# A change to a kernel

A Trainium2 kernel in Tile for eight cores. Each change is traced through the code before it is run; then its result is given, and at the end why.

## The inputs

From the reference program:

~~~python
kernel_name = 'mk_adaln_d1_jaxref_r8_4a8789'
_drawn_inputs = setup_float32
def setup_float32(seed: int=0):
    np.random.seed(seed)
    _w = jnp.asarray
    def _L0_attn_setup():
        import jax, jax.numpy as jnp
        import numpy as np
        N_HEAD = 16
        key = jax.random.key(0)
        k1, k2, k3 = jax.random.split(key, 3)
        B, T, C = (4, 256, 256)
        x = jax.random.normal(k1, (B, T, C), dtype=jnp.float32)
        w_attn = jax.random.normal(k2, (C, 3 * C), dtype=jnp.float32) * (1.0 / np.sqrt(C))
        b_attn = jnp.zeros((3 * C,), dtype=jnp.float32)
        w_proj = jax.random.normal(k3, (C, C), dtype=jnp.float32) * (1.0 / np.sqrt(C))
        b_proj = jnp.zeros((C,), dtype=jnp.float32)
        return {'x': x, 'w_attn': w_attn, 'b_attn': b_attn, 'w_proj': w_proj, 'b_proj': b_proj}
    _L0_attn_in = _L0_attn_setup()
    def _L0_ffn_setup():
        import jax, jax.numpy as jnp
        import numpy as np
        GROUP_SIZE = 64
        def ternary_quant(w_fp32, g=GROUP_SIZE):
            w = w_fp32.astype(jnp.bfloat16)
            w_g = w.reshape(-1, g)
            scale = jnp.clip(jnp.mean(jnp.abs(w_g), axis=-1, keepdims=True), 1e-08, None)
            q = jnp.clip(jnp.round(w_g / scale), -1, 1)
            w_hat = (q * scale).reshape(w.shape)
            return w + jax.lax.stop_gradient(w_hat - w)
        def rms_norm(x):
            eps = jnp.finfo(x.dtype).eps.astype(jnp.float32)
            xf = x.astype(jnp.float32)
            inv = jax.lax.rsqrt(jnp.mean(xf * xf, axis=-1, keepdims=True) + eps)
            return (xf * inv).astype(x.dtype)
        key = jax.random.key(0)
        k1, k2, k3 = jax.random.split(key, 3)
        B, S, D = (2, 256, 256)
        H = 4 * D
        x = jax.random.normal(k1, (B, S, D), dtype=jnp.float32).astype(jnp.bfloat16)
        w_gate_up = jax.random.normal(k2, (2 * H, D), dtype=jnp.float32) * 0.02
        w_proj = jax.random.normal(k3, (D, H), dtype=jnp.float32) * 0.02
        return {'x': x, 'w_gate_up': w_gate_up, 'w_proj': w_proj}
    _L0_ffn_in = _L0_ffn_setup()
    _L0_c = _w((lambda *s: np.random.randn(*s).astype(np.float32) * 0.05)(4, 256))
    _L0_wmod = _w((lambda *s: np.random.randn(*s).astype(np.float32) * 0.05)(256, 6 * 256) * 256 ** (-0.5))
    _d = {'L0_attn_x': _L0_attn_in['x'], 'L0_attn_w_attn': _L0_attn_in['w_attn'], 'L0_attn_b_attn': _L0_attn_in['b_attn'], 'L0_attn_w_proj': _L0_attn_in['w_proj'], 'L0_attn_b_proj': _L0_attn_in['b_proj'], 'L0_ffn_w_gate_up': _L0_ffn_in['w_gate_up'], 'L0_ffn_w_proj': _L0_ffn_in['w_proj'], 'L0_c': _L0_c, 'L0_wmod': _L0_wmod}
    _x0 = _d['L0_attn_x']
    _d['L0_attn_x'] = jax.random.normal(jax.random.fold_in(jax.random.key(0), 1), (4, 256, 256), dtype=_x0.dtype)
    del _x0
    return _d
def setup_float32(seed=0):
    import zlib
    import numpy as np
    out = dict(_drawn_inputs(seed))
    spreads = {'L0_attn_b_attn': (0.0, 0.293), 'L0_attn_b_proj': (0.0, 0.303)}
    factors = {}
    for name, (base, spread) in spreads.items():
        noise = np.random.default_rng([zlib.crc32(name.encode()), seed]).standard_normal(out[name].shape)
        drawn = base * np.exp(spread * noise) if base else spread * noise
        out[name] = jnp.asarray(drawn.astype(out[name].dtype))
    for name, factor in factors.items():
        out[name] = (out[name] * factor).astype(out[name].dtype)
    return out
def setup_inputs():
    return {k: jnp.asarray(v).astype(jnp.bfloat16) for k, v in setup_float32(0).items()}
~~~

## The kernel

This version passes the check below.

~~~python
from contextlib import ExitStack
import numpy as np
import concourse.bass as bass
from concourse import mybir
BF = mybir.dt.bfloat16
F32 = mybir.dt.float32
ACT = mybir.ActivationFunctionType
ALU = mybir.AluOpType
AX = mybir.AxisListType
ET = mybir.EngineType
NEG = -1.0e30
MAGIC = 12582912.0
def input_shard_spec():
    b = ("core_a", "core_b")
    r = ("core_a", "core_b", "hbm")
    return {
        "L0_attn_x": (b, None, None),
        "L0_c": (b, None),
        "L0_ffn_w_gate_up": (r, None),
        "L0_ffn_w_proj": (None, r),
    }
def _consts():
    import ml_dtypes
    c = np.zeros((2, 128, 384), np.float32)
    k = np.arange(128)
    for h in range(2):
        tok = 2 * np.arange(64) + h
        m = np.where(k[None, :] <= tok[:, None], 0.0, NEG)
        c[h, :, 128:256] = np.concatenate([m, m])
        c[h, :, 256:384] = np.concatenate([m, m])
    return c.astype(ml_dtypes.bfloat16)
def kernel(tc, ins, outs):
    nc = tc.nc
    V, S, G, T, SP = nc.vector, nc.scalar, nc.gpsimd, nc.tensor, nc.sync
    cdram = nc.inline_tensor(_consts(), name="kconst")
    groups = [list(range(8))]
    with (
        tc.sbuf_pool(name="sb", bufs=1) as sb,
        tc.psum_pool(name="ps", bufs=1) as ps,
        ExitStack() as stack,
        tc.manual_schedule(engines={ET.PE, ET.Activation, ET.DVE, ET.Pool, ET.SP}),
    ):
        def bank(name, tag, shape=(128, 512), dt=F32):
            return ps.tile(list(shape), dt, name=name, tag=tag, bufs={"s1": 4, "s2": 3, "y": 1}[tag])
        LNEXP = "natural_log_exp_and_others"
        S.preload_act_table_set(LNEXP)
        xt = sb.tile([128, 2, 256], BF, name="xt")
        SP.dma_start(out=xt[:], in_=ins["L0_attn_x"][0].rearrange("(t p) n -> p t n", p=128))
        ct = sb.tile([128, 2], BF, name="ct")
        S.dma_start(out=ct[:], in_=ins["L0_c"][0, :].rearrange("(p k) -> p k", k=2))
        wmod = sb.tile([128, 2, 1536], BF, name="wmod")
        wm = ins["L0_wmod"].rearrange("(p k) n -> p k n", k=2)
        wa = sb.tile([128, 2, 768], BF, name="wa")
        wf = sb.tile([128, 768], BF, name="wf")
        SP.dma_start(
            out=wf[:, 0:512].rearrange("p (k n) -> p k n", k=2),
            in_=ins["L0_ffn_w_gate_up"].rearrange("(k p) n -> p k n", p=128),
        )
        S.dma_start(out=wmod[:, :, 0:512], in_=wm[:, :, 0:512])
        SP.dma_start(out=wa[:], in_=ins["L0_attn_w_attn"].rearrange("(k p) n -> p k n", p=128))
        ph = T.snap(T.partition_id() % 2)
        h = SP.snap(SP.partition_id() % 2)
        bz = sb.tile([128, 128], BF, name="bz")
        V.memset(bz[:], 0.0)
        S.dma_start(out=bz[0:6, :], in_=ins["L0_attn_b_attn"].rearrange("(a n) -> a n", a=6))
        S.dma_start(out=bz[6:8, :], in_=ins["L0_attn_b_proj"].rearrange("(a n) -> a n", a=2))
        SP.dma_start(
            out=wf[:, 512:768].rearrange("p (k n) -> p k n", k=2),
            in_=ins["L0_ffn_w_proj"].rearrange("(k p) n -> p k n", p=128),
        )
        cd = cdram[bass.ds(h, 1), :, :].rearrange("a p f -> p (a f)")
        kTx = [sb.tile([128, 2, 3, 128], BF, name="kTx%d" % p) for p in range(2)]
        for p in range(2):
            o = slice(64 - 64 * p, 128 - 64 * p)
            SP.dma_start(out=kTx[p][o].rearrange("p j t k -> p j (t k)"), in_=cd[o, :].unsqueeze(1).to_broadcast([64, 2, 384]))
        SP.dma_start(out=wmod[:, :, 512:1536], in_=wm[:, :, 512:1536])
        xo = sb.tile([128, 256], BF, name="xo")
        SP.dma_start(out=xo[:], in_=ins["L0_attn_x"][0].rearrange("(q h) n -> h q n", h=2)[bass.ds(h, 1)].rearrange("a q n -> q (a n)"))
        wp = sb.tile([128, 2, 256], BF, name="wp")
        SP.dma_start(out=wp[:], in_=ins["L0_attn_w_proj"].rearrange("(k p) n -> p k n", p=128))
        ones = sb.tile([128, 512], BF, name="ones")
        V.memset(ones[:], 1.0)
        vaug = sb.tile([128, 2, 16, 17], BF, name="vaug")
        V.memset(vaug[:], 1.0)
        eps1 = sb.tile([128, 1], F32, name="eps1")
        V.memset(eps1[:], 1e-5)
        eps2 = sb.tile([128, 1], F32, name="eps2")
        V.memset(eps2[:], float(np.finfo(np.float32).eps))
        ident = sb.tile([128, 128], BF, name="ident")
        G.memset(ident[:], 1.0)
        G.affine_select(out=ident[:], in_=ident[:], pattern=[[1, 128]], base=0, channel_multiplier=-1,
                        compare_op=ALU.is_equal, fill=0.0)
        hmx = [sb.tile([128, 4, 64], BF, name="hmx%d" % p) for p in range(2)]
        for p in range(2):
            a, o = slice(64 * p, 64 * p + 64), slice(64 - 64 * p, 128 - 64 * p)
            G.memset(hmx[p][:], 1.0)
            G.affine_select(out=hmx[p][a], in_=hmx[p][a], pattern=[[-16, 4], [0, 64]], base=0, channel_multiplier=1,
                            compare_op=ALU.is_ge, fill=0.0)
            G.affine_select(out=hmx[p][a], in_=hmx[p][a], pattern=[[16, 4], [0, 64]], base=15, channel_multiplier=-1,
                            compare_op=ALU.is_ge, fill=0.0)
            G.affine_select(out=hmx[p][o], in_=hmx[p][o], pattern=[[0, 4], [1, 64]], base=0, channel_multiplier=-1,
                            compare_op=ALU.is_equal, fill=0.0)
        qTx = [sb.tile([128, 2, 2, 64], BF, name="qTx%d" % p) for p in range(2)]
        for p in range(2):
            V.memset(qTx[p][:], 1.0)
        pT = sb.tile([128, 4, 4, 2, 2, 64], BF, name="pT")
        G.memset(pT[:, :, :, 1, 0, :], 0.0)
        wmine = sb.tile([128, 768], BF, name="wmine")
        wall = sb.tile([128, 8, 512], BF, name="wall")
        wlp = sb.tile([128, 8, 256], BF, name="wlp")
        cc = stack.enter_context(tc.collective(replica_groups=groups, shared_outs=[wall[:], wlp[:]], sems=2))
        warm = bank("warm", "y")
        def fill(n, w=128, bk=None):
            for _ in range(n):
                T.matmul((bk or warm)[:, 0:w], lhsT=ones[:, 0:128], rhs=ones[:, 0:w], start=True, stop=True)
        fill(5, 512)
        fill(1, 256)
        w3 = wf[:].rearrange("p (g n) -> p g n", n=64)
        asum = sb.tile([128, 12], F32, name="asum")
        scl = sb.tile([128, 12], BF, name="scl")
        rcp = sb.tile([128, 12], F32, name="rcp")
        u_ = sb.tile([128, 12, 64], BF, name="u_")
        qt = sb.tile([128, 12, 64], BF, name="qt")
        wq = sb.tile([128, 768], BF, name="wq")
        def quant_a(g0_, g1_):
            V.tensor_reduce(out=asum[:, g0_:g1_], in_=w3[:, g0_:g1_], axis=AX.X, op=ALU.add, apply_absolute_value=True)
        def quant_s(a, b):
            G.tensor_scalar(out=scl[:, a:b], in0=asum[:, a:b], scalar1=1.0 / 64, scalar2=1e-8, op0=ALU.mult, op1=ALU.max)
            G.tensor_scalar(out=rcp[:, a:b], in0=scl[:, a:b], scalar1=1.0 + 2.0 ** -20, scalar2=None, op0=ALU.mult)
        def quant_u(a, b):
            V.reciprocal(out=rcp[:, a:b], in_=rcp[:, a:b])
            G.tensor_tensor(out=u_[:, a:b], in0=w3[:, a:b], in1=rcp[:, a:b].unsqueeze(2).to_broadcast([128, b - a, 64]), op=ALU.mult)
        def quant_b1(a, b):
            V.tensor_scalar(out=u_[:, a:b], in0=u_[:, a:b], scalar1=1.0, scalar2=-1.0, op0=ALU.min, op1=ALU.max)
        def quant_b2(a, b):
            V.tensor_scalar(out=qt[:, a:b], in0=u_[:, a:b], scalar1=MAGIC, scalar2=-MAGIC, op0=ALU.add, op1=ALU.add)
        def quant_c(a, b):
            G.tensor_tensor(out=wq[:, a * 64:b * 64].rearrange("p (g n) -> p g n", n=64), in0=qt[:, a:b],
                            in1=scl[:, a:b].unsqueeze(2).to_broadcast([128, b - a, 64]), op=ALU.mult)
        hn = sb.tile([128, 2, 256], BF, name="hn")
        st = sb.tile([128, 2, 6], F32, name="st")
        mv = sb.tile([128, 2, 2], F32, name="mv")
        lv = sb.tile([128, 2], F32, name="lv")
        rs = sb.tile([128, 2], F32, name="rs")
        cc_ = sb.tile([128, 2], F32, name="cc_")
        sg_ = sb.tile([128, 3, 2], F32, name="sg_")
        sc = sb.tile([128, 2], BF, name="sc")
        V.bn_stats(out=st[:, 0, :], in_=xt[:, 0, :])
        V.tensor_scalar(out=cc_[:], in0=ct[:], scalar1=-80.0, scalar2=None, op0=ALU.max)
        V.bn_stats(out=st[:, 1, :], in_=xt[:, 1, :])
        for t in range(2):
            V.bn_aggr(out=mv[:, t, :], in_=st[:, t, :])
        S.activation(out=sg_[:, 0], in_=cc_[:], func=ACT.Exp, scale=-1.0)
        S.activation(out=sg_[:, 1], in_=sg_[:, 0], func=ACT.Ln, bias=1.0)
        S.activation(out=sg_[:, 2], in_=sg_[:, 1], func=ACT.Exp, scale=-1.0)
        S.activation(out=lv[:], in_=mv[:, :, 1], func=ACT.Ln, bias=eps1[:])
        S.activation(out=rs[:], in_=lv[:], func=ACT.Exp, scale=-0.5)
        V.tensor_tensor(out=sc[:], in0=sg_[:, 2], in1=ct[:], op=ALU.mult)
        quant_a(0, 4)
        for t in range(2):
            V.tensor_scalar(out=hn[:, t, :], in0=xt[:, t, :], scalar1=mv[:, t, 0:1], scalar2=rs[:, t:t + 1],
                            op0=ALU.subtract, op1=ALU.mult)
        def modcols(mps, which, col):
            for cb in range(2):
                for k in range(2):
                    o = which * 256 + cb * 128
                    T.matmul(mps[:, col + cb:col + cb + 1], lhsT=wmod[:, k, o:o + 128], rhs=sc[:, k:k + 1],
                             start=(k == 0), stop=(k == 1))
        mc = sb.tile([128, 12], F32, name="mc")
        mps = bank("mps", "s2", (128, 4))
        hT = sb.tile([128, 2, 256], BF, name="hT")
        tps = [bank("tp%d" % cb, "s2", (128, 256)) for cb in range(2)]
        bps = bank("bps", "s1", (128, 8))
        modcols(mps, 0, 0)
        modcols(mps, 1, 2)
        V.tensor_copy(out=mc[:, 0:2], in_=mps[:, 0:2])
        V.tensor_scalar(out=mc[:, 2:4], in0=mps[:, 2:4], scalar1=1.0, scalar2=None, op0=ALU.add)
        for t in range(2):
            for cb in range(2):
                T.matmul(tps[cb][:, t * 128:(t + 1) * 128], lhsT=hn[:, t, cb * 128:(cb + 1) * 128], rhs=ident[:],
                         start=(t == 0), stop=(t == 1))
        T.matmul(bps[:], lhsT=bz[:], rhs=ident[:, 0:8], start=True, stop=True)
        quant_a(4, 8)
        quant_s(0, 8)
        V.tensor_scalar(out=hT[:, 0, :], in0=tps[0][:], scalar1=mc[:, 2:3], scalar2=mc[:, 0:1], op0=ALU.mult, op1=ALU.add)
        S.activation(out=hT[:, 1, :], in_=tps[1][:], func=ACT.Identity, scale=mc[:, 3:4], bias=mc[:, 1:2])
        V.tensor_copy(out=mc[:, 4:12], in_=bps[:])
        bvc = sb.tile([128, 2], BF, name="bvc")
        qe = [sb.tile([128, 2, 2, 4, 64], BF, name="qe%d" % p) for p in range(2)]
        def qmm(out, J):
            for cb in range(2):
                T.matmul(out, lhsT=wa[:, cb, J * 128:(J + 1) * 128], rhs=hT[:, cb, bass.ds(ph, 128, 2)], start=(cb == 0), stop=(cb == 1))
        def kmm(out, J):
            for cb in range(2):
                T.matmul(out, lhsT=wa[:, cb, 256 + J * 128:256 + (J + 1) * 128], rhs=hT[:, cb, :], start=(cb == 0), stop=(cb == 1))
        def evac_q(u, src, e):
            J, p = u // 2, u % 2
            r = slice(64 * p, 64 * p + 64)
            out, in_, b = qTx[p][r, J].rearrange("p c q -> p (c q)"), src[r], mc[r, 4 + J:5 + J]
            if e is S:
                S.activation(out=out, in_=in_, func=ACT.Identity, bias=b)
            else:
                e.tensor_scalar(out=out, in0=in_, scalar1=b, scalar2=None, op0=ALU.add)
        def evac_k(u, src):
            J, p = u // 2, u % 2
            r = slice(64 * p, 64 * p + 64)
            S.activation(out=kTx[p][r, J, 0:2].rearrange("p t k -> p (t k)"), in_=src[r], func=ACT.Identity, bias=mc[r, 6 + J:7 + J])
            G.tensor_copy(out=kTx[p][r, J, 2], in_=kTx[p][r, J, 0])
        def expand(u, c0, c1, e):
            J, p, n = u // 2, u % 2, c1 - c0
            e.tensor_tensor(out=qe[p][:, J, c0:c1], in0=qTx[p][:, J, c0:c1].unsqueeze(2).to_broadcast([128, n, 4, 64]),
                            in1=hmx[p][:].unsqueeze(1).to_broadcast([128, n, 4, 64]), op=ALU.mult)
        qp0 = bank("qp0", "s1", (128, 128))
        kp0 = bank("kp0", "s1", (128, 256))
        qmm(qp0[:], 0)
        kmm(kp0[:], 0)
        qk1 = bank("qk1", "y", (128, 384))
        qmm(qk1[:, 0:128], 1)
        kmm(qk1[:, 128:384], 1)
        quant_a(8, 12)
        quant_s(8, 12)
        evac_q(0, qp0[:], V)
        evac_k(0, kp0[:])
        evac_q(1, qp0[:], S)
        expand(0, 1, 2, V)
        quant_u(0, 12)
        evac_k(1, kp0[:])
        expand(0, 0, 1, V)
        expand(1, 0, 2, V)
        evac_q(2, qk1[:, 0:128], S)
        evac_k(2, qk1[:, 128:384])
        vp = bank("vp", "s2", (128, 2, 256))
        def vmm(t):
            for cb in range(2):
                T.matmul(vp[:, t, :], lhsT=hT[:, cb, t * 128:(t + 1) * 128], rhs=wa[:, cb, 512:768], start=(cb == 0), stop=(cb == 1))
        vmm(0)
        vmm(1)
        nm = sb.tile([128, 4, 2, 2], BF, name="nm")
        def pass1(u, between=None):
            J, par = u // 2, u % 2
            hi = bank("hi%d" % u, "s1", (128, 2, 256))
            for p in range(2):
                T.matmul(hi[:, p, :], lhsT=qe[par][:, J, 1, 2 * p:2 * p + 2, :].rearrange("p a b -> p (a b)"),
                         rhs=kTx[par][:, J, 0:2, :].rearrange("p t k -> p (t k)"), start=(p == 0), stop=(p == 1))
            if between:
                between()
            lo = bank("lo%d" % u, "s1", (128, 2, 128))
            for p in range(2):
                T.matmul(lo[:, p, :], lhsT=qe[par][:, J, 0, 2 * p:2 * p + 2, :].rearrange("p a b -> p (a b)"),
                         rhs=kTx[par][:, J, 2, :], start=(p == 0), stop=(p == 1))
            def reduce(c):
                with nc.allow_low_precision(reason="row max rounded to bf16, used alike in numerator and denominator"):
                    V.tensor_reduce(out=nm[:, u, c, :], in_=(hi if c else lo)[:], axis=AX.X, op=ALU.max, negate=True)
            return reduce
        def pass2(u):
            J, par = u // 2, u % 2
            b1 = bank("b1%d" % u, "s2", (128, 4, 64))
            T.matmul(b1[:], lhsT=kTx[par][:, J, 1, :], rhs=qe[par][:, J, 1], start=True, stop=False)
            b0 = bank("b0%d" % u, "s2", (128, 2, 4, 64))
            T.matmul(b0[:, 1], lhsT=kTx[par][:, J, 0, :], rhs=qe[par][:, J, 1], start=True, stop=False)
            T.matmul(b0[:, 0], lhsT=kTx[par][:, J, 2, :], rhs=qe[par][:, J, 0], start=False, stop=False)
            def shift(out, c, p, stop):
                T.matmul(out[:, 2 * p:2 * p + 2, :], lhsT=nm[:, u, c, p:p + 1].to_broadcast([128, 128]), rhs=ident[:],
                         start=False, stop=stop)
            def finish():
                for p in range(2):
                    shift(b1, 1, p, p == 1)
                S.activation(out=pT[:, u, :, 1, 1, :], in_=b1[:], func=ACT.Exp, scale=0.25)
                for p in range(2):
                    shift(b0[:, 1], 1, p, False)
                for p in range(2):
                    shift(b0[:, 0], 0, p, p == 1)
                S.activation(out=pT[:, u, :, 0].rearrange("k i c q -> k c i q"), in_=b0[:], func=ACT.Exp, scale=0.25)
            return finish
        def pv(u, yp):
            for i in range(4):
                hd = 4 * u + i
                for t in range(2):
                    T.matmul(yp[:, hd % 8, :], lhsT=pT[:, u, i, t].rearrange("k c q -> k (c q)"), rhs=vaug[:, t, hd, :],
                             start=(t == 0), stop=(t == 1))
        def quant_t():
            wtp = bank("wtp", "s1", (128, 768), BF)
            for rb in range(2):
                for db in range(2):
                    T.transpose(wtp[:, db * 256 + rb * 128:db * 256 + (rb + 1) * 128],
                                wq[:, rb * 256 + db * 128:rb * 256 + (db + 1) * 128], ident[:])
            for cb in range(2):
                T.transpose(wtp[:, 512 + cb * 128:512 + (cb + 1) * 128], wq[:, 512 + cb * 128:512 + (cb + 1) * 128], ident[:])
            V.tensor_copy(out=wmine[:, 0:512], in_=wtp[:, 0:512])
            state["wtp"] = wtp
        def gather_w():
            for dst, src, sem in ((wall, wmine[:, 0:512], cc.sems[0]), (wlp, wmine[:, 512:768], cc.sems[1])):
                inc = cc.remote_dma_broadcast_einops(dst[:], src, remote_sem=sem, repeat="R p f -> S p R f")
                cc.wait_inc(sem, inc, acquire=[dst[:]])
            stack.close()
        mc2 = sb.tile([128, 4], F32, name="mc2")
        gm = sb.tile([128, 4], F32, name="gm")
        gs = sb.tile([128, 4], F32, name="gs")
        gc = sb.tile([128, 4], BF, name="gc")
        bpg = sb.tile([128, 2], BF, name="bpg")
        grow = sb.tile([128, 512], BF, name="grow")
        wpg = sb.tile([128, 2, 256], BF, name="wpg")
        state = {}
        def gates_alloc():
            state["mps2"] = bank("mps2", "s2", (128, 8))
        def gates_a():
            mps2 = state["mps2"]
            modcols(mps2, 3, 0)
            modcols(mps2, 4, 2)
            modcols(mps2, 2, 4)
            modcols(mps2, 5, 6)
        def gates_b(step):
            g = state["mps2"][:, 4:8]
            if step == 0:
                V.tensor_scalar(out=gs[:], in0=g, scalar1=0.0, scalar2=0.5, op0=ALU.is_ge, op1=ALU.subtract)
            elif step == 1:
                V.scalar_tensor_tensor(out=gm[:], in0=g, scalar=4.0, in1=gs[:], op0=ALU.mult, op1=ALU.mult)
            elif step == 2:
                V.scalar_tensor_tensor(out=gc[:], in0=gm[:], scalar=0.5, in1=gs[:], op0=ALU.max, op1=ALU.mult)
            else:
                G.tensor_tensor(out=bpg[:], in0=mc[:, 10:12], in1=gc[:, 0:2], op=ALU.mult)
        def gates_m():
            mps2 = state["mps2"]
            S.copy(out=bvc[:], in_=mc[:, 8:10])
            S.copy(out=mc2[:, 0:2], in_=mps2[:, 0:2])
            S.activation(out=mc2[:, 2:4], in_=mps2[:, 2:4], func=ACT.Identity, bias=1.0)
        def gates_c(g):
            if g == 0:
                state["gps"] = bank("gps", "s1")
            gps = state["gps"]
            for i in (2 * g, 2 * g + 1):
                T.matmul(gps[:, i * 128:(i + 1) * 128], lhsT=gc[:, i:i + 1].to_broadcast([128, 128]), rhs=ident[:],
                         start=True, stop=True)
        def gates_d(g):
            S.copy(out=grow[:, g * 256:g * 256 + 256], in_=state["gps"][:, g * 256:g * 256 + 256])
            if g == 0:
                G.tensor_tensor(out=wpg[:], in0=wp[:], in1=grow[:, 0:256].unsqueeze(1).to_broadcast([128, 2, 256]), op=ALU.mult)
        red = pass1(0)
        red(1)
        red(0)
        evac_q(3, qk1[:, 0:128], S)
        evac_k(3, qk1[:, 128:384])
        S.copy(out=vaug[:, :, :, 0:16], in_=vp[:].rearrange("p t (h d) -> p t h d", d=16))
        red = pass1(1, lambda: pass2(0)())
        expand(2, 0, 2, V)
        quant_b1(0, 12)
        red(1)
        quant_b2(0, 12)
        quant_c(0, 12)
        red(0)
        red = pass1(2)
        gates_alloc()
        gates_a()
        gates_b(0)
        expand(3, 0, 2, V)
        gates_b(1)
        red(1)
        gates_b(2)
        gates_b(3)
        red(0)
        pass2(1)()
        gates_m()
        ypa = bank("ypa", "y", (128, 8, 17))
        red = pass1(3)
        red(1)
        pv(0, ypa)
        quant_t()
        red(0)
        pass2(2)()
        V.tensor_copy(out=wmine[:, 512:768], in_=state["wtp"][:, 512:768])
        gather_w()
        gates_c(0)
        gates_d(0)
        pass2(3)()
        pv(1, ypa)
        yn = sb.tile([128, 256], BF, name="yn")
        yT = sb.tile([128, 2, 128], BF, name="yT")
        rc = sb.tile([128, 2, 8], F32, name="rc")
        def norm(half, yp):
            V.reciprocal(out=rc[:, half, :], in_=yp[:, :, 16])
            V.tensor_tensor(out=yn[:, half * 128:(half + 1) * 128].rearrange("p (h d) -> p h d", d=16), in0=yp[:, :, 0:16],
                            in1=rc[:, half, :].unsqueeze(2).to_broadcast([128, 8, 16]), op=ALU.mult)
        def ytrans(half):
            ytp = bank("ytp%d" % half, "s2", (128, 128), BF)
            T.transpose(ytp[:], yn[:, half * 128:(half + 1) * 128], ident[:])
            V.tensor_copy(out=yT[:, half], in_=ytp[:])
        wpb = sb.tile([128, 8, 256], BF, name="wpb")
        norm(0, ypa)
        ypb = bank("ypb", "s1", (128, 8, 17))
        gates_c(1)
        gates_d(1)
        for j in range(4):
            G.tensor_tensor(out=wpb[:, j, :], in0=wlp[:, j, :], in1=grow[:, 256:512], op=ALU.mult)
        pv(2, ypb)
        zp = bank("zp", "s1", (128, 256))
        T.matmul(zp[:], lhsT=ident[:], rhs=xo[:], start=True, stop=False)
        for cb in range(2):
            T.matmul(zp[:, cb * 128:(cb + 1) * 128], lhsT=bpg[:, cb:cb + 1].to_broadcast([128, 128]), rhs=ident[:], start=False, stop=False)
        pv(3, ypb)
        ytrans(0)
        T.matmul(zp[:], lhsT=yT[:, 0, :], rhs=wpg[:, 0, :], start=False, stop=False)
        norm(1, ypb)
        junk = bank("junk", "y")
        for cb in range(2):
            T.matmul(zp[:], lhsT=bvc[:, cb:cb + 1].to_broadcast([128, 128]), rhs=wpg[:, cb, :], start=False, stop=False)
        ytrans(1)
        fill(3, bk=junk)
        T.matmul(zp[:], lhsT=yT[:, 1, :], rhs=wpg[:, 1, :], start=False, stop=True)
        x1 = zp
        st2 = sb.tile([128, 6], F32, name="st2")
        mv2 = sb.tile([128, 2], F32, name="mv2")
        lv2 = sb.tile([128, 1], F32, name="lv2")
        rs2 = sb.tile([128, 1], F32, name="rs2")
        V.bn_stats(out=st2[:], in_=x1[:])
        V.bn_aggr(out=mv2[:], in_=st2[:])
        S.activation(out=lv2[:], in_=mv2[:, 1:2], func=ACT.Ln, bias=eps1[:])
        S.activation(out=rs2[:], in_=lv2[:], func=ACT.Exp, scale=-0.5)
        S.preload_act_table(ACT.Silu)
        x1s = sb.tile([128, 256], F32, name="x1s")
        h2 = sb.tile([128, 256], BF, name="h2")
        dg = sb.tile([128, 128], BF, name="dg")
        h2T = sb.tile([128, 2, 128], BF, name="h2T")
        fill(18, bk=junk)
        V.tensor_scalar(out=h2[:], in0=x1[:], scalar1=mv2[:, 0:1], scalar2=None, op0=ALU.subtract)
        V.tensor_scalar(out=dg[:], in0=ident[:], scalar1=rs2[:], scalar2=None, op0=ALU.mult)
        tp2 = [bank("tp2%d" % cb, "s2", (128, 128)) for cb in range(2)]
        for cb in range(2):
            T.matmul(tp2[cb][:], lhsT=h2[:, cb * 128:(cb + 1) * 128], rhs=dg[:], start=True, stop=True)
        for cb in range(2):
            V.tensor_scalar(out=h2T[:, cb, :], in0=tp2[cb][:], scalar1=mc2[:, 2 + cb:3 + cb], scalar2=mc2[:, cb:cb + 1],
                            op0=ALU.mult, op1=ALU.add)
        fill(6, bk=junk)
        wg = wall[:]
        def wcol(db, hid):
            r, o = hid // 256, hid % 256
            return wg[:, r, db * 256 + o:db * 256 + o + 128]
        fT = sb.tile([128, 8, 128], BF, name="fT")
        sg = sb.tile([128, 8, 128], BF, name="sg")
        chunks = [(0, 2), (2, 2), (4, 2), (6, 2)]
        V.tensor_tensor(out=wpb[:, 4:8, :], in0=wlp[:, 4:8, :],
                        in1=grow[:, 256:512].unsqueeze(1).to_broadcast([128, 4, 256]), op=ALU.mult)
        gps_ = [bank("gp%d" % i, "s2", (128, 2, 128)) for i in range(3)]
        gps_.append(None)
        ups_ = [None] * 4
        def gmm(ci, ten, base):
            for db in range(2):
                for j in range(2):
                    T.matmul(ten[:, j, :], lhsT=wcol(db, base + (2 * ci + j) * 128), rhs=h2T[:, db, :],
                             start=(db == 0 and j == 0), stop=(db == 1 and j == 1))
        def gate_act(ci):
            S.activation(out=sg[:, 2 * ci:2 * ci + 2, :], in_=gps_[ci][:], func=ACT.Silu)
        def upp_mul(ci):
            V.tensor_tensor(out=fT[:, 2 * ci:2 * ci + 2, :], in0=ups_[ci][:], in1=sg[:, 2 * ci:2 * ci + 2, :], op=ALU.mult)
        def gate(ci):
            if gps_[ci] is None:
                gps_[ci] = bank("gp%d" % ci, "s2", (128, 2, 128))
            gmm(ci, gps_[ci], 0)
            gate_act(ci)
        def upp(ci):
            ups_[ci] = bank("up%d" % ci, "s1", (128, 2, 128))
            gmm(ci, ups_[ci], 1024)
            upp_mul(ci)
        ups_[0] = bank("up0", "s1", (128, 2, 128))
        for db in range(2):
            for ten, base in ((gps_[0], 0), (ups_[0], 1024)):
                for j in range(2):
                    T.matmul(ten[:, j, :], lhsT=wcol(db, base + j * 128), rhs=h2T[:, db, :],
                             start=(db == 0 and j == 0), stop=(db == 1 and j == 1))
        gate_act(0)
        upp_mul(0)
        S.copy(out=x1s[:], in_=x1[:])
        gate(1)
        upp(1)
        gate(2)
        gate(3)
        S.preload_act_table_set(LNEXP)
        upp(2)
        upp(3)
        gram = bank("gram", "s2", (128, 128))
        fp = bank("fp", "s1", (128, 256))
        def gramm(js):
            for j in js:
                T.matmul(gram[:], lhsT=fT[:, j, :], rhs=fT[:, j, :], start=(j == 0), stop=(j == 7))
        def fpm(js):
            for j in js:
                T.matmul(fp[:], lhsT=fT[:, j, :], rhs=wpb[:, j, :], start=(j == 0), stop=(j == 7))
        gramm(range(0, 4))
        fpm(range(0, 2))
        gramm(range(4, 8))
        fpm(range(2, 8))
        gj = sb.tile([128, 128], F32, name="gj")
        ss = sb.tile([128, 1], F32, name="ss")
        V.scalar_tensor_tensor(out=gj[:], in0=gram[:], scalar=1.0 / 1024, in1=ident[:], op0=ALU.mult, op1=ALU.mult, accum_out=ss[:])
        li = sb.tile([128, 1], F32, name="li")
        ri = sb.tile([128, 1], F32, name="ri")
        S.activation(out=li[:], in_=ss[:], func=ACT.Ln, bias=eps2[:])
        S.activation(out=ri[:], in_=li[:], func=ACT.Exp, scale=-0.5)
        ot = sb.tile([128, 256], BF, name="ot")
        V.scalar_tensor_tensor(out=ot[:], in0=fp[:], scalar=ri[:], in1=x1s[:], op0=ALU.mult, op1=ALU.add)
        oall = sb.tile([128, 8, 256], BF, name="oall")
        ov = outs[0].rearrange("b (p h) c -> p b (h c)", h=2)
        with tc.collective(replica_groups=groups, shared_outs=[oall[:]], sems=2) as cc:
            for i, sem in enumerate(cc.sems):
                inc = cc.remote_dma_broadcast_einops(oall[64 * i:64 * i + 64], ot[64 * i:64 * i + 64], remote_sem=sem,
                                                     repeat="R p f -> S p R f")
                cc.wait_inc(sem, inc, acquire=[oall[64 * i:64 * i + 64]])
        for i, e in enumerate((SP, S)):
            e.dma_start(out=ov[64 * i:64 * i + 64], in_=oall[64 * i:64 * i + 64].rearrange("p (b h) c -> p b (h c)", h=2))
~~~

## The check

Each version is built for the chip and then run in the instruction-level simulator with its race detector on. The run must end, and the outputs must be finite and agree with the reference within bounds. A version can fail by a data race, a semaphore race, a deadlock, NaN or inf, wrong values, a read of memory that it has not written, or a refusal by the build. The simulator fills memory that was never written with NaN and refuses most reads of bytes that still belong to an earlier tile. Tile gives a tile its slot at its first write; tiles of one tag take their slots in the order in which the code first writes them, while other ready work may be reordered; a deadlock over slots is found when the kernel is built. The race detector takes semaphore waits and drains, with what follows from them, as order. Queue order serves between TensorE's matmuls and transposes, except in the row-tile case below; on another engine it does not order a compute instruction's write after an earlier compute instruction's read, whatever the distance. It also counts as data races, when nothing orders them, two engines on one PSUM bank and 32-partition quadrant, reads included; two matmuls from different row tiles of one tiling mode into one bank and quadrant; and two Pool instructions in which different Q7 cores both read or both write the same 16 partitions, the cores being counted from each operand's start partition. A wait on an engine's compute instruction covers its earlier compute instructions. Most reads of SBUF or PSUM bytes last written under another tensor's name are refused, padding included.

## Change 1, to the kernel above

~~~diff
--- before.py
+++ after.py
@@ -2,6 +2,7 @@
 import numpy as np
 import concourse.bass as bass
 from concourse import mybir
+from concourse.libnrt import PhysicalAddress, get_dma_mask_from_physical, logical_to_physical_core_id
 BF = mybir.dt.bfloat16
 F32 = mybir.dt.float32
 ACT = mybir.ActivationFunctionType
@@ -10,6 +11,7 @@
 ET = mybir.EngineType
 NEG = -1.0e30
 MAGIC = 12582912.0
+NODE = 128
 def input_shard_spec():
     b = ("core_a", "core_b")
     r = ("core_a", "core_b", "hbm")
@@ -499,10 +501,16 @@
         V.scalar_tensor_tensor(out=ot[:], in0=fp[:], scalar=ri[:], in1=x1s[:], op0=ALU.mult, op1=ALU.add)
         oall = sb.tile([128, 8, 256], BF, name="oall")
         ov = outs[0].rearrange("b (p h) c -> p b (h c)", h=2)
-        with tc.collective(replica_groups=groups, shared_outs=[oall[:]], sems=2) as cc:
-            for i, sem in enumerate(cc.sems):
-                inc = cc.remote_dma_broadcast_einops(oall[64 * i:64 * i + 64], ot[64 * i:64 * i + 64], remote_sem=sem,
-                                                     repeat="R p f -> S p R f")
-                cc.wait_inc(sem, inc, acquire=[oall[64 * i:64 * i + 64]])
+        with tc.collective(replica_groups=groups, shared_outs=[oall[:]], sems=1) as cc:
+            for arm in tc.SwitchCoreId([ET.Pool], n=2 * NODE):
+                r = arm.logical % 8
+                dst = PhysicalAddress.from_phys(logical_to_physical_core_id(arm.logical - r, arm.node_id_4 & 1, trn_type="TRN2"))
+                mask = get_dma_mask_from_physical(arm.pa.phys, dst.phys)
+                cc.remote_dma(oall[:, r, :], ot[:], remote_sem=cc.sems[0], pid=dst.pnc, routing_id=dst.rid, dma_engine_mask=mask)
+                if r == 0:
+                    total = sum(bin(get_dma_mask_from_physical(
+                        logical_to_physical_core_id(arm.logical + k, arm.node_id_4 & 1, trn_type="TRN2"), dst.phys)).count("1")
+                        for k in range(8))
+                    cc.wait_inc(cc.sems[0], total, acquire=[oall[:]])
         for i, e in enumerate((SP, S)):
             e.dma_start(out=ov[64 * i:64 * i + 64], in_=oall[64 * i:64 * i + 64].rearrange("p (b h) c -> p b (h c)", h=2))
~~~

### Trace

1. The diff, hunk by hunk.
 - Hunk 1 imports `PhysicalAddress`, `get_dma_mask_from_physical` and `logical_to_physical_core_id`.
 - Hunk 2 adds the constant `NODE = 128`. It touches no memory.
 - Hunk 3 rewrites the last collective. `sems=2` becomes `sems=1`. Two half-tile broadcasts become one `cc.remote_dma` of all 128 partitions of `ot` into `oall[:, r, :]` at one destination core. The wait moves under `if r == 0`. The two output DMAs on SP and ScalarE stay. Buffers touched are `ot` [128, 256] bf16, `oall` [128, 8, 256] bf16, and one remote semaphore. No PSUM bank and no pool tag changes.

2. Imports and `NODE`. The loop `tc.SwitchCoreId([ET.Pool], n=2 * NODE)` makes 256 arms, each with a logical id, `arm.logical`. With groups of eight, ids 0 to 7 give `r` = 0 to 7, id 100 gives `r = 4`, and id 255 gives `r = 7`. Each physical core takes exactly one arm. No arm issues more than one transfer, so descriptors and instructions executed per core stay small. The code size of 256 arms on Pool is larger than before; the printed lines do not show a limit on it.

3. Where does each arm send? `arm.logical - r` is the group's first core: for 0 it is 0, for 3 it is 0, for 7 it is 0, for 100 it is 96. So all eight members address rank 0 only. Slots are `oall[:, 0, :]` to `oall[:, 7, :]` of that one core, each 256 elements of 2 bytes, which is 512 bytes per partition. Eight times 512 is 4096 bytes, exactly the free size of `oall`. The slots are disjoint, so the eight arriving writes do not overlap on rank 0.

4. Is the source ready? `ot` is written by `V.scalar_tensor_tensor(out=ot[:], ...)` on VectorE before the collective, and `cc.remote_dma(oall[:, r, :], ot[:], ...)` reads it under that same name. Tile tracks the read after write and generates the wait. The source closes, and source and destination shapes are both [128, 256] bf16.

5. Does the semaphore count on rank 0 agree with what arrives? The wait asks for `total`, a sum over `k in range(8)` of the set bits of the mask from core `arm.logical + k` to `dst`. Since this line runs only for `r == 0`, `arm.logical + k` runs over the group, for instance 0 to 7. Each sender passes the mask formed by the same function from its own `arm.pa.phys` to `dst.phys`. If each engine in a mask posts one increment, as the Trainium skill's DMA page describes for participating engines, the eight sums add up to `total`, and only the full sum passes the wait. One semaphore shared by eight transfers is harmless here, because the wait asks for the sum of all and not for a prefix. The builder's own increment for `remote_dma` is not printed, so the constant is only consistent with that reading.

6. What is read on rank 0 after it? `cc.wait_inc(cc.sems[0], total, acquire=[oall[:]])` covers the whole tile, and the SP and ScalarE DMAs read `oall[0:64]` and `oall[64:128]`. These follow the acquire through Tile's dependencies. On rank 0 every byte of `oall` has landed before it is read.

7. What do the other seven cores do? In the passing code each core ran `cc.remote_dma_broadcast_einops(..., repeat="R p f -> S p R f")`, so each `oall` on each core received eight slots, and each core waited on both semaphores. The change takes both away for `r` = 1 to 7: no member sends to them, and `if r == 0` skips the wait in their arms. The final loop stands outside the switch:
 `e.dma_start(out=ov[64 * i:64 * i + 64], in_=oall[64 * i:64 * i + 64]...)`
 It runs for `i` = 0 on SP and `i` = 1 on ScalarE on all eight cores.

8. Who writes `oall` on rank 1 before that read? The lines naming `oall` are its allocation, the collective's `shared_outs=[oall[:]]`, the `remote_dma` destination, the `acquire` and the two reads. Allocation writes nothing. The remote write from rank 1 names `oall` but lands at `dst`, which is rank 0. So on rank 1 no byte of `oall` has a writer. Rank 4 and rank 7 come out the same.

9. Could the bytes hold something legal by accident? `oall` is in pool `sb` with `bufs=1` and its own name, so it shares no slot with an earlier tile; its bytes on ranks 1 to 7 are the simulator's fill for unwritten memory, NaN. The DMAs read 2 × 64 partitions × 4096 bytes of this and copy it to `outs[0]` of those cores. No condition on the core id guards the read.

10. Does a hang come first? The seven ranks without a wait have nothing to wait for, and rank 0's wait is fed by eight sends: seven from the other ranks, which depend on no rank-0 progress after the collective's opening, and rank 0's own, which stands before the wait. Does a race come first? On rank 0 the acquire orders the reads, and on the others no remote write arrives to race with. Neither intervenes ahead of the unwritten read.

11. Weighing. The destination, slots and count on rank 0 fit together. The certain fault on the printed lines is that seven of eight cores read a tile no instruction wrote there. It occurs on every schedule. It could show as NaN in the outputs of those cores, but the read itself comes before the output. The remaining doubt is whether only rank 0's run and output are examined; in that case the line that closes the riskiest access is `cc.wait_inc(cc.sems[0], total, acquire=[oall[:]])`. The forecast is a failure by a read of never-written memory.

Verdict before the run: it reads memory that it has not written, or goes out of bounds (chance of passing: 33 in 100).

### Result

The version read memory that it had not written, or went out of bounds.

~~~text
concourse.bass_interp.WorkerFailure: Worker process crashed during simulation: 2 (exit code 1), 3 (exit code 1), 4 (exit code 1), 5 (exit code 1), 6 (exit code 1)
Worker 2 raised RuntimeError: Attempt to read data for sbuf tensor oall_597 (id: 75) accessed memory that's uninitialized
(The other workers' errors are in this exception's `raised`, and on stderr.)
~~~

## Why change 1 failed

Another version passed the same check. Against the failing version:

~~~diff
--- before.py
+++ after.py
@@ -386,6 +386,8 @@
             ytp = bank("ytp%d" % half, "s2", (128, 128), BF)
             T.transpose(ytp[:], yn[:, half * 128:(half + 1) * 128], ident[:])
             V.tensor_copy(out=yT[:, half], in_=ytp[:])
+        oall = sb.tile([128, 8, 256], BF, name="oall")
+        G.memset(oall[:], 0.0)
         wpb = sb.tile([128, 8, 256], BF, name="wpb")
         norm(0, ypa)
         ypb = bank("ypb", "s1", (128, 8, 17))
@@ -499,7 +501,6 @@
         S.activation(out=ri[:], in_=li[:], func=ACT.Exp, scale=-0.5)
         ot = sb.tile([128, 256], BF, name="ot")
         V.scalar_tensor_tensor(out=ot[:], in0=fp[:], scalar=ri[:], in1=x1s[:], op0=ALU.mult, op1=ALU.add)
-        oall = sb.tile([128, 8, 256], BF, name="oall")
         ov = outs[0].rearrange("b (p h) c -> p b (h c)", h=2)
         with tc.collective(replica_groups=groups, shared_outs=[oall[:]], sems=1) as cc:
             for arm in tc.SwitchCoreId([ET.Pool], n=2 * NODE):
~~~

The fault is a read of bytes that seven cores never receive. In every arm `dst` comes from `arm.logical - r`, so `cc.remote_dma(oall[:, r, :], ot[:], ...)` lands only on the group's first core. The removed `cc.remote_dma_broadcast_einops(..., repeat="R p f -> S p R f")` had filled `oall` on all eight. The output loop `for i, e in enumerate((SP, S)):` stayed outside the switch, so every core still copies its own `oall` to `outs[0]`. Worker 2 stops there: `oall` is "uninitialized". The reader is one of those two DMAs, since no other instruction reads `oall`; the message names the tensor but not the instruction.

The deciding rule, that memory never written may as a rule not be read, comes from the stated check and the message.

In the repair, `oall = sb.tile(...)` moves earlier and `G.memset(oall[:], 0.0)` gives every core's copy a writer. The other seven cores then store zeros, and the sends still reach only the first core. The memset therefore makes those bytes defined without supplying results there. It passes, which suggests the check does not need the result on those cores; the comparison lines are not printed.

On a chip the unrepaired cores would store whatever their SBUF held. Whether that harms depends on whether anyone uses their outputs, which the printed code does not settle.

The trace in hindsight. The forecast was right and so was the cause. Steps 3, 7 and 8 decided it: one destination, an unguarded read, no writer elsewhere.

Step 7 is false in "skips the wait in their arms" as far as it means no wait applies. Here `cc.wait_inc` executes nothing by itself, and a reader of `oall` after the join waits for the largest total over the arms, so cores without the call are padded up to it. Step 10's "have nothing to wait for" falls with it. The missing data is unaffected.

Step 5 rested on a guess about how `remote_dma` counts. The repaired version keeps that count and passes, which settles the doubt for the simulator. Step 11's doubt, that only the first core's run might be examined, is settled: workers 2 to 6 crashed.

To carry over. When a broadcast to all cores becomes a send to one, check every later read of the receiving buffer that still runs on the other cores, and who writes it there.
